# A change to a kernel

A Trainium2 kernel in raw Bass. Each change is traced through the code before it is run; then its result is given, and at the end why.

## The inputs

From the reference program:

~~~python
kernel_name = 'mk_seq_postln_d2_jaxref_r8_7fea7b'
~~~

The reference program's inputs, by name, type and shape:

~~~text
L0_attn_x: float32 [8, 256, 256]
L0_attn_in_proj_w: float32 [768, 256]
L0_attn_in_proj_b: float32 [768]
L0_attn_short_w: float32 [768, 1, 3]
L0_attn_short_b: float32 [768]
L0_attn_mlp_w0: float32 [64, 3]
L0_attn_mlp_b0: float32 [64]
L0_attn_sin_freq: float32 [1, 64]
L0_attn_mlp_w1: float32 [64, 64]
L0_attn_mlp_b1: float32 [64]
L0_attn_mlp_w2: float32 [64, 64]
L0_attn_mlp_b2: float32 [64]
L0_attn_mlp_w3: float32 [256, 64]
L0_attn_filter_bias: float32 [256]
L0_attn_out_proj_w: float32 [256, 256]
L0_attn_out_proj_b: float32 [256]
L0_ffn_W1: float32 [1024, 256]
L0_ffn_W2: float32 [256, 1024]
L0_ffn_W3: float32 [1024, 256]
L1_attn_Wq: float32 [256, 256]
L1_attn_Wk: float32 [256, 64]
L1_attn_Wv: float32 [256, 64]
L1_attn_Wo: float32 [256, 256]
L1_ffn_w_gate: float32 [256, 64]
L1_ffn_w_shared_up: float32 [256, 128]
L1_ffn_w_shared_down: float32 [64, 256]
L1_ffn_w_up: float32 [64, 256, 64]
L1_ffn_w_down: float32 [64, 32, 256]
~~~

## The kernel

This version passes the check below. Parts that the changes do not touch are left out, as marked.

~~~python
from contextlib import ExitStack
import concourse.bass as bass
from concourse import mybir
F32 = mybir.dt.float32
F32R = mybir.dt.float32r
BF16 = mybir.dt.bfloat16
U32 = mybir.dt.uint32
I32 = mybir.dt.int32
ALU = mybir.AluOpType
ACT = mybir.ActivationFunctionType
AX_X = mybir.AxisListType.X
P = 128
NB, L, D = 8, 256, 256
TOK = NB * L
LT = L // P
# ... lines 16 to 26 left out
ET = E // EPT
# ... lines 28 to 37 left out
CODE, GATE, DEST = D, D + 8, D + 14
RW = D + 20
# ... lines 40 to 43 left out
XBUF, YBUF, KBUF = 6, 3, 4
MATS = ["cos_t", "msin_t", "cos_w", "msin_w", "icos", "imsin", "sumsel", "tri", "had"]
def mixed_kernel(nc, x, xT, w_in, conv, mlp, w_out, b_out, w1, w3, w2, wqv, wo, wgate, ident_in, mats, decay, wexp,
                 out):
    with ExitStack() as ctx:
        layers_memory = ExitStack()
        def sb(name, shape, dt=F32):
            return layers_memory.enter_context(nc.sbuf_tensor(name, shape, dt))
# ... lines 52 to 58 left out
        xtok = keep_sb("xtok", [P, NB * LT, D])
# ... lines 60 to 73 left out
        before = keep_sb("before", [P, E], BF16)
        onesb = keep_sb("onesb", [P, P], BF16)
        trib = keep_sb("trib", [P, P], BF16)
        send = keep_sb("send", [P, LT, RW])
# ... lines 78 to 81 left out
        dests_both = keep_sb("dests", [P, 2, LT, TOPK])
        dests, dests_step = dests_both[:, 0, :, :], dests_both[:, 1, :, :]
# ... lines 84 to 87 left out
        lnC = keep_sb("lnC", [P, LT, D])
        lnC_in = keep_sb("lnC_in", [P, LT, D])
        ident_sb = keep_sb("ident_sb", [P, P])
        win = sb("win", [P, DT, 3 * D])
        u = sb("u", [P, CH, L + 2])
        uc = sb("uc", [P, CH, L])
# ... lines 94 to 100 stand in the diff
        lnA, lnA_in = sb("lnA", [P, LT, D]), sb("lnA_in", [P, LT, D])
        wout = sb("wout", [P, DT, D])
        w2_sb = sb("w2_sb", [P, HT, D])
        w13hi = sb("w13hi", [P, 2, DT, HID], F32R)
        w13raw = lent("w13raw", [P, 2, DT, HID])
        w13lo = sb("w13lo", [P, 2, DT, HID], F32R)
        x1hi = sb("x1hi", [P, DT, L], F32R)
        x1lo = sb("x1lo", [P, DT, L], F32R)
        th = sb("th", [P, 2, L])
        hT = sb("hT", [P, HT, L])
        lnB, lnB_in = sb("lnB", [P, LT, D]), sb("lnB_in", [P, LT, D])
        decay_sb, taps = lnB, lnB_in
        mats_sb = sb("mats_sb", [P, len(MATS), P])
        mat = {name: mats_sb[:, n, :] for n, name in enumerate(MATS)}
        conv_sb = sb("conv_sb", [P, 5 * CH])
        bin_sb, sw, sbias = conv_sb[:, 0:CH], conv_sb[:, CH:4 * CH].rearrange("p (k c) -> p k c", k=3), \
            conv_sb[:, 4 * CH:5 * CH]
        bias2 = sb("bias2", [P, CH])
        store_c = lent("store_c", [P, 2 * HT * D])
        qpad = sb("qpad", [P, LT, HQ, 4, DH], F32R)
        sb("store_c_rest", [P, HT * D])
# ... lines 122 to 124 left out
        bout = send[:, 0, 0:D]
        slot_int, own_int, dest_int = x3s[:, 0, 0:E].bitcast(I32), x3s[:, 0, E:2 * E].bitcast(I32), \
            x3s[:, 1, 0:LT * TOPK].bitcast(I32)
        wqv_sb = sb("wqv_sb", [P, DT, QV])
        wo_sb = sb("wo_sb", [P, DT, D])
        rms_eps = sb("rms_eps", [P, HQ + HKV])
# ... lines 131 to 145 left out
        x2T = sb("x2T", [P, DT, L])
        ms = sb("ms", [P, LT, HQ + HKV])
        rs = sb("rs", [P, LT, HQ + HKV])
        kpad = sb("kpad", [P, LT, HKV, 4, DH], F32R)
        identr = sb("identr", [P, P], F32R)
        vaug = sb("vaug", [P, LT, HKV, 32])
        QT = sb("QT", [P, HKV, 2, L], F32R)
        KT = sb("KT", [P, HKV, L], F32R)
        yT = sb("yT", [P, G, L])
        ynT = yT[:, 0:DT, :]
        rden = sb("rden", [P, LT, G, HKV])
        store_q = sb("store_q", [P, LT * G * P])
# ... lines 158 to 177 left out
        back = wex[:, 0:ET, :].rearrange("p (n t a) w -> p n t (a w)", n=KBUF, t=LT)
# ... lines 179 to 188 left out
        s_zero, s_sent, s_wex = sem("s_zero"), sem("s_sent"), sem("s_wex")
# ... lines 190 to 194 left out
        i_dve, i_pool, i_pe, i_act = (sem("i_" + n) for n in ("dve", "pool", "pe", "act"))
        i_w13hi, i_w13 = sem("i_w13hi"), sem("i_w13")
        i_w2 = sem("i_w2")
        i_w2pe = sem("i_w2pe")
        i_w2done = sem("i_w2done")
        i_bias2 = sem("i_bias2")
        i_zero = sem("i_zero")
        i_ids = sem("i_ids")
# ... lines 203 to 209 stand in the diff
                   g_mt h_up h_th h_v h_g h_h g_tr g_xa g_xb g_up g_th g_g g_h g_dn g_ya g_yb
                   e_pe e_half e_p e_sum e_acc e_st e_var e_pow e_rstd e_ln""".split()
        S = {n: sem(n) for n in names}
        class Chain:
            def __init__(self, eng, s, per=None):
                self.eng, self.s, self.per, self.n = eng, s, per, 0
# ... lines 216 to 219 left out
            def link(self, ins):
                self.n += 1
                ins.then_inc(self.s, 1)
            def settle(self):
                self.eng.wait_ge(self.s, self.n if self.per is None else self.b * self.per + self.n)
        def at(eng, name, b, k, per):
            eng.wait_ge(S[name], b * per + k)
        def ago(eng, name, b, k, per):
            if not (isinstance(b, int) and b == 0):
                eng.wait_ge(S[name], (b - 1) * per + k)
        def hold():
            nc.vector.memset(scratch[:, :], 0.0)
        def tiles(b):
            return bass.ds(b * LT, LT)
        def toks(b):
            return bass.ds(b * L, L)
# ... lines 236 to 253 stand in the diff
                    n = {"F": 0, "H": 0, "A": a, "B": b, "C": c, "R": r, "S": s, "T": r}[step[0]]
                    if n is not None and step in steps:
                        steps[step](n)
            turn(0, None, None, None, None, FIRST)
            if after_first:
                after_first()
            turn(1, 0, None, None)
            turn(2, 1, 0, None)
            turn(3, 2, 1, 0)
# ... lines 263 to 269 stand in the diff
                eng.wait_ge(s_sent, b * 16 * LT * TOPK)
        def first_two_through(eng):
            at(eng, "a_kept", NB - 1, 1, 1)
            at(eng, "b_kept", NB - 1, 1, 1)
            at(eng, "b_x2T", NB - 1, 1, 1)
        def at_first(b):
            return isinstance(b, int) and b == 0
        block = ctx.enter_context(nc.Block())
        @block.sync
        def _(sp):
# ... lines 280 to 296 left out
            zero = send[:, LT - 1, :]
            sp.dma_start(xdisp.rearrange("(p r) w -> p r w", p=P),
                         zero.unsqueeze(1).broadcast_to([P, NSLOT // P, RW])).then_inc(s_zero, 16)
            sp.dma_start(routed.rearrange("(p r) w -> p r w", p=P),
                         zero[:, 0:D].unsqueeze(1).broadcast_to([P, TOK * TOPK // P, D])).then_inc(s_zero, 16)
# ... lines 302 to 304 left out
            sp.wait_ge(s_sent, NB * 16 * LT * TOPK)
# ... lines 306 to 312 left out
            for b in range(NB):
# ... lines 314 to 317 left out
                sp.dma_start(back[:, b % KBUF, :, :], rows).then_inc(s_back[b % KBUF], 16)
            for n in range(2):
                sp.wait_ge(s_out[n], 16 * (NB // 2))
        @block.scalar
        def _(act):
# ... lines 323 to 327 left out
            def f_sine(k):
                act.wait_ge(i_dve, 6 * (k + 1))
# ... lines 330 to 334 left out
            def a_u(b, part):
                at(act, "a_full", b, part + 1, 9)
                ago(act, "a_yx" if part == 2 else "a_vT", b, 1, 1)
# ... lines 338 to 347 left out
            def a_spec(b, k):
# ... lines 349 to 351 left out
                nc.scalar.activation((Vr, Vi)[k][:, :, :], halves(bank[0]), ACT.Copy)\
                    .then_inc(S[("a_Vr", "a_Vi")[k]], 1)
# ... lines 354 to 357 left out
            def b_th(b, h):
# ... lines 359 to 361 left out
                else:
                    ago(act, "b_g", b, h + 7, 8)
                nc.scalar.activation(th[:, h % 2, :], bank[1 + h % 2][:, 0:L], ACT.Tanh, scale=0.5)\
                    .then_inc(S["b_th"], 1)
            def b_x2T(b):
                at(act, "b_full", b, 10, 10)
                ago(act, "c_qv", b, 1, 1)
                nc.scalar.activation(x2T[:, :, :], halves(bank[2]), ACT.Copy).then_inc(S["b_x2T"], 1)
            def c_sq(b):
                at(act, "c_qv", b, 1, 1)
                ago(act, "c_ssum", b, 1, 1)
# ... lines 373 to 375 left out
                ago(act, "c_pv", b, 4, 4)
# ... lines 377 to 382 left out
            def c_qtc(b):
                at(act, "c_qt", b, 1, 1)
                ago(act, "c_s", b, 8, 8)
# ... lines 386 to 389 left out
            def c_exp(b, n):
                if n >= 2:
                    at(act, "c_pv", b, n - 1, 4)
                else:
                    ago(act, "c_pv", b, n + 3, 4)
# ... lines 395 to 413 left out
            def r_copies(b):
                at(act, "r_ln", b, 2, 2)
                sent_before(act, b)
                act.wait_ge(s_zero, 32)
                nc.scalar.activation(send[:, :, 0:D], lnC[:, :, :], ACT.Copy).then_inc(S["c_copy"], 1)
            def c_sc(b):
                at(act, "c_lg", b, 1, 1)
                ago(act, "c_pick", b, 1, 1)
                nc.scalar.activation(rep[:, :, :], bank[5][:, 0:LT * E].rearrange("p (t e) -> p t e", t=LT),
                                     ACT.Tanh, scale=0.5).then_inc(S["c_sc"], 1)
            def h_act(r):
                if r == 0:
                    first_two_through(act)
                at(act, "h_up", r, 1, 1)
                ago(act, "h_h", r, 1, 1)
                nc.scalar.activation(gshared[:, :], bank[r % 2][0:HS, :], ACT.Tanh, scale=0.5).then_inc(S["h_th"], 1)
                nc.scalar.activation(vshared[:, :], bank[r % 2][HS:2 * HS, :], ACT.Copy).then_inc(S["h_v"], 1)
            steps = {**{f"F.{k}": lambda _, k=k: f_sine(k) for k in range(3)}, "A.u0": lambda b: a_u(b, 0),
# ... lines 432 to 438 stand in the diff
            steps.update({f"F.{6 + q}": lambda _, q=q: w13_upper(q) for q in range(2)})
            layers(act, steps)
            def g_half(j):
                act.wait_ge(S["g_tr"], 2 * j + 1)
                if j >= 2:
                    act.wait_ge(S["g_up"], j - 1)
# ... lines 445 to 468 left out
            for b in range(NB):
# ... lines 470 to 472 left out
        def _(pe):
            mm, tr = nc.tensor.matmul, nc.tensor.transpose
            ident = ident_sb[:, :]
            def f_pe(k):
# ... lines 477 to 479 left out
                elif k < 3:
                    pe.wait_ge(i_act, k)
                    mm(bank[3][0:FO, 0:L], (m1, m2)[k - 1], hf, start=True, stop=True).then_inc(i_pe, 1)
                elif k == 3:
# ... lines 484 to 487 left out
                else:
                    pe.wait_ge(i_dve, 20)
                    pe.wait_ge(s_mat, 32)
                    for q, (first, wide) in enumerate((("cos_t", "cos_w"), ("msin_t", "msin_w"))):
                        view = halves(bank[1 + q])
                        mm(view[:, 0, :], mat[first], taps[:, 0, :], start=True, stop=True)
                        mm(view[:, 1, :], mat[first], taps[:, 1, :], start=True, stop=False)
# ... lines 495 to 504 left out
            def a_u(b, part):
                a_wait(b, part)
                if at_first(b) and part == 0:
# ... lines 508 to 513 left out
                last.then_inc(S["a_full"], 1)
# ... lines 515 to 518 left out
            def a_vT(b):
# ... lines 520 to 526 left out
                last.then_inc(S["a_full"], 1)
            def a_dft(b, k):
# ... lines 529 to 532 left out
                last.then_inc(S["a_full"], 1)
            def a_idft(b):
                a_wait(b, 6)
                at(pe, "a_Yr", b, 1, 1)
                at(pe, "a_Yi", b, 1, 1)
                for m in range(DT):
                    for t in range(LT):
                        o = halves(bank[0])[:, m, t * P:(t + 1) * P]
                        mm(o, Yr[:, t, m * P:(m + 1) * P], mat["icos"], start=True, stop=False)
                        last = mm(o, Yi[:, t, m * P:(m + 1) * P], mat["imsin"], start=False, stop=True)
                last.then_inc(S["a_full"], 1)
            def a_out(b):
                a_wait(b, 7)
                at(pe, "a_yx", b, 1, 1)
                if at_first(b):
# ... lines 548 to 552 left out
                last.then_inc(S["a_full"], 1)
            def turn_rows(dst, src, b, normed):
                for t in range(LT):
                    at(pe, normed, b, t + 1, 2)
                    for m in range(DT):
                        last = tr(halves(dst)[:, m, t * P:(t + 1) * P], src[:, t, m * P:(m + 1) * P], ident)
                return last
            def a_tr(b):
                a_wait(b, 8)
                turn_rows(bank[0], lnA, b, "a_ln").then_inc(S["a_full"], 1)
            def b_up(b, h):
                if h == 0:
                    at(pe, "a_x1T", b, 1, 1)
                if h >= 2:
                    at(pe, "b_h", b, h - 1, 8)
                elif h == 0:
                    ago(pe, "b_free", b, 1, 1)
                else:
                    ago(pe, "b_x2T", b, 1, 1)
# ... lines 572 to 576 left out
                last.then_inc(S["b_full"], 1)
            def b_down(b, part):
                t, hidden = part // 2, range(part % 2 * HT // 2, (part % 2 + 1) * HT // 2)
                at(pe, "b_h", b, HT - 1 if part == 0 else HT, 8)
                if part == 0 and at_first(b):
# ... lines 582 to 585 left out
                if part == 2 * LT - 1:
                    last.then_inc(S["b_full"], 1)
            def b_tr(b):
                at(pe, "b_h", b, HT, 8)
                turn_rows(bank[2], lnB, b, "b_ln").then_inc(S["b_full"], 1)
            def c_qv(b):
                at(pe, "b_x2T", b, 1, 1)
                ago(pe, "c_yn", b, 2, 2)
                for t in range(LT):
                    for c in range(DT):
                        last = mm(bank[3 + t][:, 0:QV], x2T[:, c, t * P:(t + 1) * P], wqv_sb[:, c, :],
                                  start=c == 0, stop=c == DT - 1)
                last.then_inc(S["c_qv"], 1)
# ... lines 599 to 605 stand in the diff
                       qpad[:, t, 2 * n:2 * n + 2, :, :].rearrange("p h s d -> p (h s d)"), identr[:, :],
                       start=True, stop=True)
                at(pe, "c_q", b, 1, 2)
                for n in (0, 1, 4, 5, 6, 7):
                    turn_heads(n, 0)
                at(pe, "c_q", b, 2, 2)
# ... lines 612 to 621 left out
            def c_s(b, n):
# ... lines 623 to 625 left out
                for i in range(4):
# ... lines 627 to 630 left out
                    elif n and i % 2 == 0:
# ... lines 632 to 645 left out
            def c_den(b):
                at(pe, "c_y", b, 2, 2)
                at(pe, "c_p", b, 8, 8)
                for t in range(LT):
                    for g in range(G):
                        last = tr(bank[3 + t][:, g * P:(g + 1) * P], yT[:, g, t * P:(t + 1) * P], ident)
                last.then_inc(S["c_den"], 1)
            def c_back(b):
                for t in range(LT):
                    at(pe, "c_yn", b, t + 1, 2)
                    for m in range(DT):
                        last = tr(halves(bank[6])[:, m, t * P:(t + 1) * P], ytok[:, t, m * P:(m + 1) * P], ident)
# ... lines 658 to 665 left out
            def c_tr(b):
                at(pe, "c_wod", b, 1, 1)
                turn_rows(bank[5], lnC, b, "r_ln").then_inc(S["c_tr"], 1)
# ... lines 669 to 697 left out
            steps = {**{f"F.{k}": lambda _, k=k: f_pe(k) for k in range(5)}, "A.u0": lambda b: a_u(b, 0),
# ... lines 699 to 766 left out
        def _(dve):
# ... lines 768 to 772 left out
            V.tensor_tensor(bias2[:, :], bin_sb, sw[:, 2, :], ALU.mult).then_inc(i_bias2, 1)
            dve.wait_ge(i_bias2, 2)
            V.tensor_tensor(bias2[:, :], bias2[:, :], sbias, ALU.add).then_inc(i_bias2, 1)
            dve.wait_ge(s_filt, 32)
            def f_argument(k):
                dve.wait_ge(i_pe, k + 1)
                setup.link(V.tensor_scalar(arg, bank[3][0:FO, 0:L], mb[:, k:k + 1], mb[:, 3:4], ALU.add, ALU.mult))
                setup.settle()
                setup.link(V.tensor_scalar(turns, arg, 1.0 / TWO_PI, ROUND, ALU.mult, ALU.add))
                setup.settle()
                setup.link(V.tensor_scalar(turns, turns, ROUND, None, ALU.subtract))
                setup.settle()
                for part in (TWO_PI_HI, TWO_PI_LO):
                    setup.link(V.scalar_tensor_tensor(out=arg, in0=turns, scalar=-part, in1=arg,
                                                      op0=ALU.mult, op1=ALU.add))
                    setup.settle()
                setup.link(V.tensor_scalar(arg, arg, PI_SAFE, -PI_SAFE, ALU.min, ALU.max))
            def f_taps():
                dve.wait_ge(i_pe, 4)
                setup.link(V.tensor_tensor(taps[:, :, :], halves(bank[3]), decay_sb[:, :, :], ALU.mult))
                setup.settle()
                setup.link(V.tensor_tensor(taps[0:1, 0, :], taps[0:1, 0, :], fb, ALU.add))
            def f_spectra():
                dve.wait_ge(i_pe, 5)
                setup.link(V.tensor_copy(Kr[:, :, :], halves(bank[1])))
                setup.link(V.tensor_copy(Ki[:, :, :], halves(bank[2])))
                setup.settle()
            f_steps = {"F.0": lambda _: f_argument(0), "F.1": lambda _: f_argument(1), "F.2": lambda _: f_argument(2),
                       "F.3": lambda _: f_taps(), "F.4": lambda _: f_spectra()}
            def w13_rest(q):
                dve.wait_ge(i_w13hi, q + 1)
                V.tensor_tensor(w13lo[:, q, :, :], w13raw[:, q, :, :], w13hi[:, q, :, :].bitcast(F32), ALU.subtract)\
# ... lines 805 to 810 left out
            chains = {k: Chain(dve, S[k.lower() + "_dve"]) for k in "ABCR"}
            def stats(key, b, rows):
                ch, k = chains[key], key.lower()
                for t in range(LT):
                    ch.link(V.bn_stats(stat[key][:, t, :], rows[:, t, :]))
                ch.settle()
# ... lines 817 to 820 left out
            def norm(key, b, rows, normed):
                k = key.lower()
                at(dve, k + "_rstd", b, 1, 1)
                for t in range(LT):
                    V.tensor_scalar(normed[:, t, :], rows[:, t, :], mv[key][:, t, 0:1], rstd[key][:, t:t + 1],
                                    ALU.subtract, ALU.mult).then_inc(S[k + "_ln"], 1)
            def a_conv(b, part):
                ch = chains["A"]
                if part == 0:
                    ch.begin(b)
                at(dve, "a_u", b, part + 1, 3)
                for q in range(2):
                    m = 4 - 2 * part + q
                    ch.link(V.scalar_tensor_tensor(out=uc[:, m, :], in0=u[:, m, 1:L + 1], scalar=sw[:, 1, m:m + 1],
                                                   in1=uc[:, m, :], op0=ALU.mult, op1=ALU.add))
                ch.settle()
                for q in range(2):
                    m = 4 - 2 * part + q
                    ins = V.scalar_tensor_tensor(out=uc[:, m, :], in0=u[:, m, 0:L], scalar=sw[:, 0, m:m + 1],
                                                 in1=uc[:, m, :], op0=ALU.mult, op1=ALU.add)
                    if q == 0:
                        ch.link(ins)
                ins.then_inc(S["a_conv"], 1)
                if part == 1:
# ... lines 845 to 867 stand in the diff
                V.tensor_tensor(yx[:, :, :], halves(bank[0]), uc[:, 0:2, :], ALU.mult).then_inc(S["a_yx"], 1)
            def a_ln(b):
                at(dve, "a_full", b, 8, 9)
                if isinstance(b, int) and b < 2:
                    dve.wait_ge(i_bout, b + 1)
                V.tensor_tensor(lnA_in[:, :, :], halves(bank[0]), xtok[:, tiles(b), :],
                                ALU.add).then_inc(S["a_free"], 1)
                at(dve, "a_free", b, 1, 1)
                stats("A", b, lnA_in)
            def a_ln2(b):
                ago(dve, "a_full", b, 9, 9)
                ago(dve, "a_kept", b, 1, 1)
                norm("A", b, lnA_in, lnA)
            def a_x1lo(b):
                at(dve, "a_x1hi", b, 1, 1)
                V.tensor_tensor(x1lo[:, :, :], halves(bank[0]), x1hi[:, :, :].bitcast(F32), ALU.subtract)\
                    .then_inc(S["a_x1T"], 1)
            def b_h(b, h):
                ch = chains["B"]
                if h == 0:
                    ch.begin(b)
                    ago(dve, "b_full", b, 9, 10)
                at(dve, "b_th", b, h + 1, 8)
                o = halves(bank[1 + h % 2])
                V.scalar_tensor_tensor(out=hT[:, h, :], in0=th[:, h % 2, :], scalar=1.0, in1=o[:, 0, :],
                                       op0=ALU.add, op1=ALU.mult).then_inc(S["b_g"], 1)
                at(dve, "b_g", b, h + 1, 8)
                V.tensor_tensor(hT[:, h, :], hT[:, h, :], o[:, 1, :], ALU.mult).then_inc(S["b_h"], 1)
            def b_ln(b):
                at(dve, "b_full", b, 9, 10)
                at(dve, "a_kept", b, 1, 1)
                V.tensor_tensor(lnB_in[:, :, :], halves(bank[1]), xtok[:, tiles(b), :], ALU.add)\
                    .then_inc(S["b_free"], 1)
                at(dve, "b_free", b, 1, 1)
                stats("B", b, lnB_in)
            def b_ln2(b):
                ago(dve, "b_full", b, 10, 10)
                ago(dve, "b_kept", b, 1, 1)
                norm("B", b, lnB_in, lnB)
            def c_q(b):
                ch = chains["C"]
                ch.begin(b)
                at(dve, "c_sq", b, 1, 1)
                if at_first(b):
                    dve.wait_ge(i_pads, 1)
                ago(dve, "c_rs", b, 2, 2)
                V.tensor_reduce(ms[:, :, :], sq[:, :, :].rearrange("p t (h d) -> p t h d", d=DH), AX_X, ALU.add)\
                    .then_inc(S["c_ms"], 1)
            def c_split(b):
                ch = chains["C"]
                at(dve, "c_v", b, 1, 1)
                ago(dve, "c_qt", b, 1, 1)
                for t in range(LT):
                    at(dve, "c_rs", b, t + 1, 2)
                    for n, dst, lo in ((HQ, qn[:, t, :], 0), (HKV, kn[:, t, :], HQ)):
                        heads = bank[3 + t][:, lo * DH:(lo + n) * DH].rearrange("p (h d) -> p h d", d=DH)
                        ch.link(V.tensor_tensor(dst.rearrange("p (h d) -> p h d", d=DH), heads,
                                                rs[:, t, lo:lo + n].unsqueeze(2).broadcast_to([P, n, DH]), ALU.mult))
                    ch.settle()
                    q = qn[:, t, :].rearrange("p (h d) -> p h d", d=DH)
                    k = kn[:, t, :].rearrange("p (h d) -> p h d", d=DH)
                    for s in (0, 2):
                        ch.link(V.tensor_copy(kpad[:, t, :, s, :], k))
                    ch.link(V.tensor_copy(qpad[:, t, :, 0:2, :], q.unsqueeze(2).broadcast_to([P, HQ, 2, DH])))
                    ch.settle()
                    V.tensor_tensor(kpad[:, t, :, 1, :], k, kpad[:, t, :, 0, :].bitcast(F32), ALU.subtract)
                    V.tensor_tensor(qpad[:, t, :, 2:4, :], q.unsqueeze(2).broadcast_to([P, HQ, 2, DH]),
                                    qpad[:, t, :, 0:2, :].bitcast(F32), ALU.subtract).then_inc(S["c_q"], 1)
# ... lines 936 to 942 left out
            def c_y(b, p):
                at(dve, "c_pv", b, 2 * p + 2, 4)
                if p == 0:
                    ago(dve, "c_wo", b, 1, 1)
                V.tensor_copy(yT[:, 2 * p:2 * p + 2, :], halves(bank[7])).then_inc(S["c_y"], 1)
            def c_rden(b):
# ... lines 949 to 953 left out
                for t in range(LT):
                    V.tensor_tensor(ytok[:, t, :].rearrange("p (n d) -> p n d", d=DH), heads[:, t, :, 0:DH],
                                    rden[:, t, :, :].rearrange("p g h -> p (g h)").unsqueeze(2)
                                    .broadcast_to([P, HQ, DH]), ALU.mult).then_inc(S["c_yn"], 1)
            def c_ln(b):
                at(dve, "c_ss", b, 1, 1)
                ago(dve, "c_rms", b, 1, 1)
                V.tensor_reduce(ssq[:, :], sq[:, :, 0:D], AX_X, ALU.add).then_inc(S["c_ssum"], 1)
            def r_ln(b):
                ch = chains["R"]
# ... lines 964 to 966 left out
                for t in range(LT):
                    row = xtok[:, bass.ds(b * LT + t, 1), :].rearrange("p o d -> p (o d)")
                    last = V.scalar_tensor_tensor(out=lnC_in[:, t, :], in0=halves(bank[5])[:, t, :],
                                                  scalar=rms[:, t:t + 1], in1=row,
                                                  op0=ALU.mult, op1=ALU.add)
                    if t == 0:
                        ch.link(last)
                last.then_inc(S["c_wod"], 1)
                ch.settle()
                at(dve, "c_wod", b, 1, 1)
                stats("R", b, lnC_in)
            def r_ln2(b):
                ago(dve, "c_tr", b, 1, 1)
                ago(dve, "r_kept", b, 1, 1)
                ago(dve, "c_copy", b, 1, 1)
                norm("R", b, lnC_in, lnC)
            def c_route(b):
                ch = chains["R"]
                at(dve, "c_sc", b, 1, 1)
                ch.link(V.tensor_scalar(sc[:, :, :], rep[:, :, :], 0.5, 0.5, ALU.mult, ALU.add))
                ch.settle()
                hold()
                for t in range(LT):
                    ch.link(V.max(top[:, t, :], sc[:, t, :]))
                ch.settle()
                ch.link(V.tensor_reduce(tsum[:, :], top[:, :, 0:TOPK], AX_X, ALU.add))
                ch.link(V.memset(top[:, :, TOPK:8], -1.0))
                ch.settle()
                hold()
                for t in range(LT):
                    ch.link(V.match_replace(rep[:, t, :], top[:, t, :], sc[:, t, :], -2.0))
                ch.settle()
                ago(dve, "c_before", b, 1, 1)
                ago(dve, "c_pos", b, 1, 1)
                V.tensor_tensor(picked[:, :, :], rep[:, :, :], sc[:, :, :], ALU.not_equal).then_inc(S["c_pick"], 1)
                ch.link(V.reciprocal(tsum[:, :], tsum[:, :]))
                at(dve, "c_pick", b, 1, 1)
                ch.link(V.tensor_tensor(sc[:, :, :], sc[:, :, :], picked[:, :, :], ALU.mult))
                ch.settle()
            def c_slots(b):
                ch = chains["R"]
# ... lines 1008 to 1016 stand in the diff
                ch.link(V.tensor_tensor(key[:, :, :], slot_base[:, :].unsqueeze(1).broadcast_to([P, LT, E]), pos,
# ... lines 1018 to 1024 stand in the diff
                ch.settle()
                for t in range(LT):
                    ch.link(V.tensor_scalar(kept[:, t, :], kept[:, t, :], tsum[:, t:t + 1], 0.5, ALU.mult, ALU.mult))
                ch.link(V.tensor_scalar(slots[:, :, :], codes, -1.0, float(NSLOT), ALU.mult, ALU.add))
                ch.settle()
                spare = lnC_in[:, :, :].rearrange("p t (n e) -> p (t n) e", e=E)
                for t in range(LT):
                    for k in range(TOPK):
                        n = t * TOPK + k
                        if n == 8:
                            ch.link(last)
                            ch.settle()
                        last = V.scalar_tensor_tensor(out=spare[:, n % 8, :], in0=key[:, t, :], scalar=codes[:, t, k:k + 1],
                                                      in1=kept[:, t, :], op0=ALU.is_equal, op1=ALU.mult,
                                                      accum_out=send[:, t, GATE + k:GATE + k + 1])
                last.then_inc(S["c_slot"], 1)
            def h_dve(r):
                if r == 0:
                    first_two_through(dve)
                at(dve, "h_th", r, 1, 1)
                at(dve, "h_v", r, 1, 1)
                h = hshared[:, r * RTOK:(r + 1) * RTOK]
                V.scalar_tensor_tensor(out=gshared[:, :], in0=gshared[:, :], scalar=1.0, in1=bank[r % 2][0:HS, :],
                                       op0=ALU.add, op1=ALU.mult).then_inc(S["h_g"], 1)
                at(dve, "h_g", r, 1, 1)
# ... lines 1050 to 1059 stand in the diff
            layers(dve, steps, w2_back)
            def g_half(j):
                dve.wait_ge(S["g_tr"], 2 * j + 2)
                if j >= 2:
                    dve.wait_ge(S["g_up"], j - 1)
                V.tensor_copy(gxT[:, j % 2, 1, :], bank[3][:, :]).then_inc(S["g_xb"], 1)
            def g_meta(j):
                dve.wait_ge(s_gx[j % XBUF], 16 * (j // XBUF + 1))
                row = gx[:, j % XBUF, :, :]
                V.tensor_tensor(mine[:, j, :, :], row[:, :, CODE:CODE + TOPK], own[:, j * EPT:(j + 1) * EPT].unsqueeze(2)
                                .broadcast_to([P, EPT, TOPK]), ALU.is_equal).then_inc(S["g_mt"], 1)
                dve.wait_ge(S["g_mt"], 4 * j + 1)
                V.tensor_tensor(both[:, j, :, :, :], row[:, :, GATE:RW].rearrange("p e (q k) -> p e q k", q=2),
                                mine[:, j, :, :].unsqueeze(2).broadcast_to([P, EPT, 2, TOPK]), ALU.mult)\
                    .then_inc(S["g_mt"], 1)
                dve.wait_ge(S["g_mt"], 4 * j + 2)
                V.tensor_reduce(gate_dest[:, j, :, :], both[:, j, :, :, :], AX_X, ALU.add).then_inc(S["g_mt"], 1)
                dve.wait_ge(S["g_mt"], 4 * j + 3)
                V.tensor_scalar(where[:, j, :], gate_dest[:, j, :, 1], float(NOWHERE), None, ALU.add)\
                    .then_inc(S["g_mt"], 1)
            def g_hidden(j):
# ... lines 1081 to 1084 left out
                V.scalar_tensor_tensor(out=h, in0=gth[:, j % 2, :], scalar=1.0, in1=bank[j % 2][:, 0:CAP],
                                       op0=ALU.add, op1=ALU.mult).then_inc(S["g_g"], 1)
                dve.wait_ge(S["g_g"], j + 1)
                V.tensor_tensor(h, h, bank[j % 2][:, CAP:2 * CAP], ALU.mult).then_inc(S["g_h"], 1)
            def g_rows(j):
# ... lines 1090 to 1092 left out
                for i in (2, 3):
                    last = V.tensor_scalar(gy[:, j % YBUF, i, :], bank[4 + i][:, 0:D],
                                           gate_dest[:, j, i, 0:1], None, ALU.mult)
# ... lines 1096 to 1106 left out
            def e_sum(b):
                if b >= 2:
                    at(dve, "e_ln", b - 2, LT, LT)
                for t in range(LT):
                    n = b * LT + t
                    dve.wait_ge(S["e_pe"], n + 1)
                    V.tensor_tensor(lnE_in[:, b % 2, t, :], bank[n % 4][:, 0:D], xtok[:, n, :], ALU.add)\
# ... lines 1114 to 1116 left out
                V.tensor_tensor(lnE_in[:, b % 2, :, :], lnE_in[:, b % 2, :, :], half[:, b % 2, :, :], ALU.add)\
# ... lines 1118 to 1127 left out
            def e_norm(b):
# ... lines 1129 to 1131 left out
                for t in range(LT):
                    V.tensor_scalar(lnE[:, b % 2, t, :], lnE_in[:, b % 2, t, :], mvE[:, b % 2, t, 0:1],
                                    rstdE[:, b % 2, t:t + 1], ALU.subtract, ALU.mult).then_inc(S["e_ln"], 1)
            for b in range(NB):
# ... lines 1136 to 1138 left out
            e_norm(NB - 1)
        @block.gpsimd
        def _(pool):
# ... lines 1142 to 1147 left out
            Gp.memset(send[:, LT - 1, :], 0.0).then_inc(i_zero, 1)
            Gp.memset(dests_step[:, :, :], float(L * TOPK))
# ... lines 1150 to 1156 left out
            Gp.tensor_copy(dests[:, :, :].rearrange("p t k -> p (t k)"), dest_int[:, :]).then_inc(i_ids, 1)
# ... lines 1158 to 1164 left out
            def with_bias(some):
                pool.wait_ge(s_x, 32)
                for t in some:
                    last = Gp.tensor_tensor(out=xtok[:, t, :], in0=xtok[:, t, :], in1=bout[:, :], op=ALU.add)
                last.then_inc(i_bout, 1)
            def w2_across():
                pool.wait_ge(s_w2l, 16)
                src, dst = w2_sb, w2_tmp
                for n, step in enumerate((1, 2, 4)):
                    s = src[:, :, :].rearrange("p (o two i) d -> p o two i d", two=2, i=step)
                    d = dst[:, :, :].rearrange("p (o two i) d -> p o two i d", two=2, i=step)
                    for o in range(HT // (2 * step)):
                        Gp.tensor_tensor(out=d[:, o, 0], in0=s[:, o, 0], in1=s[:, o, 1], op=ALU.add)
                        last = Gp.tensor_tensor(out=d[:, o, 1], in0=s[:, o, 0], in1=s[:, o, 1], op=ALU.subtract)
# ... lines 1179 to 1182 left out
            def rstd_of(key, b):
                k = key.lower()
                at(pool, k + "_var", b, 1, 1)
                ago(pool, k + "_ln", b, 2, 2)
                Gp.tensor_tensor(out=rstd[key][:, :], in0=mv[key][:, :, 1], in1=ln_eps[:, :], op=ALU.add)\
                    .then_inc(S[k + "_pool"], 1)
                at(pool, k + "_pool", b, 1, 1)
                Gp.tensor_tensor(out=rstd[key][:, :], in0=rstd[key][:, :], in1=mhalf[:, 0:LT], op=ALU.pow)\
                    .then_inc(S[k + "_rstd"], 1)
            def keep(key, b, src):
# ... lines 1193 to 1220 stand in the diff
                keep("B", b, lnB)
            def c_rs(b):
                at(pool, "c_ms", b, 1, 1)
                ago(pool, "c_q", b, 2, 2)
                for t in range(LT):
                    last = Gp.tensor_tensor(out=rs[:, t, :], in0=ms[:, t, :], in1=rms_eps[:, :], op=ALU.add)
# ... lines 1227 to 1231 left out
            def c_rows(b):
                at(pool, "c_ssum", b, 1, 1)
                ago(pool, "c_wod", b, 1, 1)
                Gp.tensor_tensor(out=rms[:, :], in0=ssq[:, :], in1=rms_eps[:, 0:LT], op=ALU.add)\
# ... lines 1236 to 1238 left out
            def r_rows(b):
                keep("R", b, lnC)
            def c_before(b):
                at(pool, "c_pos", b, 1, 1)
                Gp.tensor_tensor(out=before[:, :], in0=before[:, :], in1=picked[:, 0, :], op=ALU.add)\
                    .then_inc(S["c_cnt"], 1)
                at(pool, "c_cnt", b, 1, 1)
                Gp.tensor_tensor(out=before[:, :], in0=before[:, :], in1=picked[:, 1, :], op=ALU.add)\
                    .then_inc(S["c_before"], 1)
            def r_send(b):
                at(pool, "c_slot", b, 1, 1)
                at(pool, "c_copy", b, 1, 1)
                goes = send[:, :, DEST:DEST + TOPK]
                Gp.tensor_tensor(out=goes, in0=dests[:, :, :], in1=dests_step[:, :, :], op=ALU.add)\
                    .then_inc(S["c_ids"], 1)
                at(pool, "c_ids", b, 1, 1)
                Gp.tensor_tensor(out=dests[:, :, :], in0=dests[:, :, :], in1=dests_step[:, :, :], op=ALU.add)
                for t in range(LT):
                    for k in range(TOPK):
                        Gp.indirect_dma_start(
# ... lines 1259 to 1265 stand in the diff
            steps["F.5"] = lambda _: with_bias(range(LT))
            layers(pool, steps, lambda: with_bias(range(LT, NB * LT)))
            for j in range(GROUPS):
                pool.wait_ge(S["g_ya"], j + 1)
                pool.wait_ge(S["g_yb"], j + 1)
                pool.wait_ge(S["g_mt"], 4 * j + 4)
# ... lines 1272 to 1276 left out
            def e_half(b):
                pool.wait_ge(s_back[b % KBUF], 16 * (b // KBUF + 1))
                ago(pool, "e_acc", b, 0, 1)
                k = TOPK // 2
                rows = [back[:, b % KBUF, :, n * D:(n + 1) * D] for n in range(k, TOPK)]
                Gp.tensor_tensor(out=half[:, b % 2, :, :], in0=rows[0], in1=rows[1], op=ALU.add)\
                    .then_inc(S["e_p"], 1)
                at(pool, "e_p", b, 1, 1)
                Gp.tensor_tensor(out=half[:, b % 2, :, :], in0=half[:, b % 2, :, :], in1=rows[2], op=ALU.add)\
                    .then_inc(S["e_half"], 1)
            def e_power(b):
                at(pool, "e_var", b, 1, 1)
                Gp.tensor_tensor(out=rstdE[:, b % 2, :], in0=mvE[:, b % 2, :, 1], in1=ln_eps[:, :], op=ALU.add)\
# ... lines 1290 to 1293 left out
            for b in range(NB):
# ... lines 1295 to 1297 left out
            e_power(NB - 1)
def kernel(**inputs):
# ... lines 1300 to 1324 left out
    laid = {
        "x": rows(x), "xT": rows(x.T),
        "w_in": rows(v["L0_attn_in_proj_w"].T),
        "conv": np.concatenate([v["L0_attn_in_proj_b"].reshape(CH, P).T] +
                               [v["L0_attn_short_w"].reshape(CH, P, 3)[:, :, k].T for k in range(3)] +
                               [v["L0_attn_short_b"].reshape(CH, P).T], axis=1),
        "w_out": rows(v["L0_attn_out_proj_w"].T), "b_out": np.broadcast_to(v["L0_attn_out_proj_b"], (P, D)),
        "w1": rows(v["L0_ffn_W1"].T), "w3": rows(v["L0_ffn_W3"].T), "w2": rows(v["L0_ffn_W2"].T),
# ... lines 1333 to 1343 left out
    square = {
# ... lines 1345 to 1350 left out
    pos = np.linspace(0.0, 1.0, L, dtype=np.float32)
# ... lines 1352 to 1378 left out
~~~

## The check

Each version is built for the chip and then run in the instruction-level simulator with its race detector on. The run must end, and the outputs must be finite and agree with the reference within bounds. A version can fail by a data race, a semaphore race, a deadlock, NaN or inf, wrong values, a read of memory that it has not written, or a refusal by the build. The simulator fills memory that was never written with NaN and refuses most reads of bytes that still belong to an earlier tile. The race detector takes semaphore waits and drains, with what follows from them, as order. Queue order serves between TensorE's matmuls and transposes, except in the row-tile case below; on another engine it does not order a compute instruction's write after an earlier compute instruction's read, whatever the distance. It also counts as data races, when nothing orders them, two engines on one PSUM bank and 32-partition quadrant, reads included; two matmuls from different row tiles of one tiling mode into one bank and quadrant; and two Pool instructions in which different Q7 cores both read or both write the same 16 partitions, the cores being counted from each operand's start partition. A wait on an engine's compute instruction covers its earlier compute instructions. Most reads of SBUF or PSUM bytes last written under another tensor's name are refused, padding included.

## Change 1, to the kernel above

~~~diff
--- before.py
+++ after.py
@@ -94,7 +94,7 @@
         vT = sb("vT", [P, DT, L])
         vtok, Yr, Yi = (sb(n, [P, LT, D]) for n in ("vtok", "Yr", "Yi"))
         Vr, Vi = uc[:, 2:4, :], uc[:, 4:6, :]
-        pr = [sb(f"pr{n}", [P, LT, D]) for n in range(4)]
+        pr = [sb(f"pr{n}", [P, LT, D]) for n in range(3)]
         Kr = sb("Kr", [P, 2, D])
         Ki = sb("Ki", [P, 2, D])
         yx = pr[0]
@@ -203,7 +203,7 @@
         i_pads = sem("i_pads")
         i_bout = sem("i_bout")
         names = """a_full a_free a_u a_conv a_vT a_vtok a_Vr a_Yr a_Yi a_yx a_ln a_x1hi a_x1T a_dve a_pool a_var
-                   a_rstd a_kept a_Vi a_pool2 b_full b_free b_th b_g b_h b_ln b_x2T b_dve b_pool b_var b_rstd
+                   a_rstd a_kept a_Vi b_full b_free b_th b_g b_h b_ln b_x2T b_dve b_pool b_var b_rstd
                    b_kept c_qv c_sq c_ms c_rs c_q c_v c_qt c_qtc c_ktc c_s c_p c_pv c_y c_den c_ssum c_yn c_wo c_ss
                    c_rms c_wod c_tr c_x3 c_dve c_pool r_pool r_var r_rstd r_kept r_ln c_lg c_sc c_pick c_pos c_key
                    c_slot c_copy c_ids c_before c_cnt r_dve c_rden c_back c_ynT
@@ -236,18 +236,18 @@
         def halves(t):
             return t.rearrange("p (a n) -> p a n", a=2)
         ORDER = """R.ln1 R.ln2 A.u0 B.up0 C.qv A.u1 R.tr B.up1 A.u2 R.logit B.up2 B.up3 C.q A.vT B.up4
-                   B.up5 A.real C.qt A.imag S.send B.up6 C.s0 B.up7 C.s1 C.p0 C.s2 R.route B.down0 B.down1
+                   B.up5 A.real C.qt A.imag S.send B.up6 C.s0 B.up7 C.s1 A.mix C.p0 C.s2 R.route B.down0 B.down1
                    A.back C.p1 A.out C.s3 C.p2 C.p3 A.ln1 A.ln2 B.down2 C.den B.down3 B.ln1 C.spread
-                   B.ln2 A.tr R.pos C.out0 C.out1 C.square B.tr""".split()
-        FIRST = """F.0 A.u0 F.1 F.2 A.u1 F.3 A.u2 A.vT F.4 A.real F.5 F.6 A.imag A.back A.out A.ln1
+                   B.ln2 A.tr R.pos R.slot C.out0 C.out1 C.square B.tr""".split()
+        FIRST = """F.0 A.u0 F.1 F.2 A.u1 F.3 A.u2 A.vT F.4 A.real F.5 F.6 A.imag A.mix A.back A.out A.ln1
                    A.ln2 A.tr F.7""".split()
         LAST_BUT_ONE = """R.ln1 B.up0 C.qv B.up1 B.up2 B.up3 R.ln2 S.send R.tr R.logit C.q B.up4 C.qt B.up5
                           B.up6 C.s0 C.s1 C.p0 C.s2 R.route B.up7 B.down0 B.down1 C.p1 C.s3 C.p2 C.p3
-                          C.den B.down2 B.down3 C.spread B.ln1 R.pos C.out0 C.out1 B.ln2 C.square
-                          T.send B.tr""".split()
-        LAST = """R.ln1 C.qv R.ln2 R.tr R.logit C.q R.route C.qt C.s0 H.0 C.s1 C.p0 C.s2 H.1 C.p1 C.s3 C.p2 C.p3
-                  C.den C.spread R.pos T.send H.2 C.out0 C.out1 C.square""".split()
-        LAST_ROUTING = "R.ln1 R.ln2 R.tr R.logit R.route R.pos T.send H.3".split()
+                          C.den B.down2 B.down3 C.spread B.ln1 R.pos R.slot C.out0 C.out1 B.ln2 C.square
+                          B.tr""".split()
+        LAST = """R.ln1 C.qv R.ln2 R.tr R.logit R.route R.pos C.q S.send H.0 C.qt C.s0 C.s1 C.p0 C.s2 H.1 C.p1 R.slot
+                  T.send C.s3 C.p2 C.p3 C.den C.spread H.2 C.out0 C.out1 C.square""".split()
+        LAST_ROUTING = "R.ln1 R.ln2 R.tr R.logit R.route R.pos R.slot T.send H.3".split()
         def layers(eng, steps, after_first=None):
             def turn(a, b, c, r, s=None, order=ORDER):
                 for step in order:
@@ -263,7 +263,7 @@
             with eng.Fori(4, NB) as i:
                 turn(i, i - 1, i - 2, i - 3, i - 4)
             turn(None, NB - 1, NB - 2, NB - 3, NB - 4, LAST_BUT_ONE)
-            turn(None, None, NB - 1, NB - 2, None, LAST)
+            turn(None, None, NB - 1, NB - 2, NB - 3, LAST)
             turn(None, None, None, NB - 1, None, LAST_ROUTING)
         def sent_before(eng, b):
             if not (isinstance(b, int) and b == 0):
@@ -432,7 +432,7 @@
                      "A.u1": lambda b: a_u(b, 1), "A.u2": lambda b: a_u(b, 2), "A.vT": a_vtok,
                      "A.real": lambda b: a_spec(b, 0), "A.imag": lambda b: a_spec(b, 1), "A.tr": a_x1T,
                      "B.tr": b_x2T, "C.qv": c_sq, "C.qt": c_qtc, "C.spread": c_ynT, "C.square": c_ss, "R.tr": c_x3,
-                     "R.logit": c_sc, "R.pos": r_copies,
+                     "R.logit": c_sc, "R.slot": r_copies,
                      **{f"H.{r}": lambda _, r=r: h_act(r) for r in range(ROUNDS)},
                      **{f"B.up{h}": lambda b, h=h: b_th(b, h) for h in range(HT)},
                      **{f"C.s{n}": lambda b, n=n: c_exp(b, n) for n in range(4)}}
@@ -599,7 +599,9 @@
             def c_qt(b):
                 at(pe, "c_v", b, 1, 1)
                 ago(pe, "c_sc", b, 1, 1)
-                if not isinstance(b, int) or b >= 2:
+                if isinstance(b, int) and b == NB - 1:
+                    at(pe, "c_key", b, 0, 1)
+                elif not isinstance(b, int) or b >= 2:
                     at(pe, "c_key", b, -1, 1)
                 def turn_heads(n, t):
                     mm(halves(bank[3 + n // 2])[:, n % 2, t * P:(t + 1) * P],
@@ -845,23 +847,27 @@
                     ch.settle()
                     at(dve, "a_conv", b, 2, 3)
                     V.tensor_tensor(vT[:, :, :], uc[:, 4:6, :], uc[:, 2:4, :], ALU.mult).then_inc(S["a_vT"], 1)
+            def spectrum(b, out, first, second, op):
+                ch = chains["A"]
+                ch.link(V.tensor_tensor(pr[0][:, :, :], Kr[:, :, :], first[:, 0:1, :].broadcast_to([P, LT, D]),
+                                        ALU.mult))
+                ch.link(V.tensor_tensor(pr[1][:, :, :], Ki[:, :, :], second[:, 0:1, :].broadcast_to([P, LT, D]),
+                                        ALU.mult))
+                ch.link(V.tensor_tensor(pr[2][:, 0, :], Kr[:, 0, :], first[:, 1, :], ALU.mult))
+                ch.link(V.tensor_tensor(pr[2][:, 1, :], Ki[:, 0, :], second[:, 1, :], ALU.mult))
+                ch.settle()
+                ch.link(V.tensor_tensor(out[:, :, :], pr[0][:, :, :], pr[1][:, :, :], op))
+                ch.link(V.tensor_tensor(pr[2][:, 0, :], pr[2][:, 0, :], pr[2][:, 1, :], op))
+                ch.settle()
+                return V.tensor_tensor(out[:, 1, :], out[:, 1, :], pr[2][:, 0, :], ALU.add)
             def a_Yr(b):
-                ch = chains["A"]
                 at(dve, "a_Vr", b, 1, 1)
                 at(dve, "a_Vi", b, 1, 1)
                 ago(dve, "a_full", b, 7, 9)
-                for blk in range(2):
-                    ch.link(V.tensor_tensor(pr[0][:, blk, :], Kr[:, blk, :], Vr[:, 0, :], ALU.mult))
-                    ch.link(V.tensor_tensor(pr[1][:, blk, :], Ki[:, blk, :], Vi[:, 0, :], ALU.mult))
-                ch.settle()
-                ch.link(V.tensor_tensor(Yr[:, :, :], pr[0][:, :, :], pr[1][:, :, :], ALU.subtract))
-                ch.settle()
-                ch.link(V.tensor_tensor(pr[0][:, 0, :], Kr[:, 0, :], Vr[:, 1, :], ALU.mult))
-                ch.link(V.tensor_tensor(pr[1][:, 0, :], Ki[:, 0, :], Vi[:, 1, :], ALU.mult))
-                ch.settle()
-                ch.link(V.tensor_tensor(Yr[:, 1, :], Yr[:, 1, :], pr[0][:, 0, :], ALU.add))
-                ch.settle()
-                V.tensor_tensor(Yr[:, 1, :], Yr[:, 1, :], pr[1][:, 0, :], ALU.subtract).then_inc(S["a_Yr"], 1)
+                spectrum(b, Yr, Vr, Vi, ALU.subtract).then_inc(S["a_Yr"], 1)
+            def a_Yi(b):
+                at(dve, "a_Yr", b, 1, 1)
+                spectrum(b, Yi, Vi, Vr, ALU.add).then_inc(S["a_Yi"], 1)
             def a_yx(b):
                 at(dve, "a_full", b, 7, 9)
                 at(dve, "a_conv", b, 3, 3)
@@ -1008,9 +1014,6 @@
                 at(dve, "c_pos", b, 1, 1)
                 if at_first(b):
                     dve.wait_ge(i_ids, 2)
-                    dve.wait_ge(s_zero, 32)
-                sent_before(dve, b)
-                codes = send[:, :, CODE:CODE + 8]
                 pos = bank[7][:, 0:LT * E].rearrange("p (t e) -> p t e", t=LT)
                 ch.link(V.scalar_tensor_tensor(out=kept[:, :, :], in0=pos, scalar=float(CAP), in1=picked[:, :, :],
                                                op0=ALU.is_lt, op1=ALU.mult))
@@ -1018,7 +1021,13 @@
                                         ALU.subtract))
                 ch.settle()
                 V.tensor_tensor(key[:, :, :], key[:, :, :], kept[:, :, :], ALU.mult).then_inc(S["c_key"], 1)
+            def r_message(b):
+                ch = chains["R"]
                 at(dve, "c_key", b, 1, 1)
+                if at_first(b):
+                    dve.wait_ge(s_zero, 32)
+                sent_before(dve, b)
+                codes = send[:, :, CODE:CODE + 8]
                 ch.link(V.tensor_tensor(kept[:, :, :], kept[:, :, :], sc[:, :, :], ALU.mult))
                 for t in range(LT):
                     ch.link(V.max(codes[:, t, :], key[:, t, :]))
@@ -1050,10 +1059,10 @@
                 V.scalar_tensor_tensor(out=h, in0=gshared[:, :], scalar=0.5, in1=vshared[:, :],
                                        op0=ALU.mult, op1=ALU.mult).then_inc(S["h_h"], 1)
             steps = {**f_steps, "A.u0": lambda b: a_conv(b, 0), "A.u1": lambda b: a_conv(b, 1),
-                     "A.u2": lambda b: a_conv(b, 2), "A.imag": a_Yr, "A.back": a_yx, "A.ln1": a_ln, "A.ln2": a_ln2,
+                     "A.u2": lambda b: a_conv(b, 2), "A.imag": a_Yr, "A.mix": a_Yi, "A.back": a_yx, "A.ln1": a_ln, "A.ln2": a_ln2,
                      "A.tr": a_x1lo, "B.ln1": b_ln, "B.ln2": b_ln2, "C.qv": c_q, "C.q": c_split, "C.qt": c_ktc,
                      "C.p1": lambda b: c_y(b, 0), "C.p3": lambda b: c_y(b, 1), "C.den": c_rden,
-                     "C.square": c_ln, "R.ln1": r_ln, "R.ln2": r_ln2, "R.route": c_route, "R.pos": c_slots,
+                     "C.square": c_ln, "R.ln1": r_ln, "R.ln2": r_ln2, "R.route": c_route, "R.pos": c_slots, "R.slot": r_message,
                      **{f"H.{r}": lambda _, r=r: h_dve(r) for r in range(ROUNDS)},
                      **{f"B.up{h}": lambda b, h=h: b_h(b, h) for h in range(HT)}}
             steps.update({f"F.{6 + q}": lambda _, q=q: w13_rest(q) for q in range(2)})
@@ -1193,28 +1202,6 @@
                 k = key.lower()
                 at(pool, k + "_ln", b, 2, 2)
                 Gp.tensor_copy(xtok[:, tiles(b), :], src[:, :, :]).then_inc(S[k + "_kept"], 1)
-            def a_Yi(b):
-                at(pool, "a_Vi", b, 1, 1)
-                if at_first(b):
-                    pool.wait_ge(i_dve, 22)
-                ago(pool, "a_full", b, 7, 9)
-                for blk in range(2):
-                    Gp.tensor_tensor(out=pr[2][:, blk, :], in0=Kr[:, blk, :], in1=Vi[:, 0, :], op=ALU.mult)
-                    last = Gp.tensor_tensor(out=pr[3][:, blk, :], in0=Ki[:, blk, :], in1=Vr[:, 0, :], op=ALU.mult)
-                last.then_inc(S["a_pool2"], 1)
-                at(pool, "a_pool2", b, 1, 4)
-                Gp.tensor_tensor(out=Yi[:, :, :], in0=pr[2][:, :, :], in1=pr[3][:, :, :], op=ALU.add)\
-                    .then_inc(S["a_pool2"], 1)
-                at(pool, "a_pool2", b, 2, 4)
-                Gp.tensor_tensor(out=pr[2][:, 0, :], in0=Kr[:, 0, :], in1=Vi[:, 1, :], op=ALU.mult)
-                Gp.tensor_tensor(out=pr[3][:, 0, :], in0=Ki[:, 0, :], in1=Vr[:, 1, :], op=ALU.mult)\
-                    .then_inc(S["a_pool2"], 1)
-                at(pool, "a_pool2", b, 3, 4)
-                Gp.tensor_tensor(out=Yi[:, 1, :], in0=Yi[:, 1, :], in1=pr[2][:, 0, :], op=ALU.add)\
-                    .then_inc(S["a_pool2"], 1)
-                at(pool, "a_pool2", b, 4, 4)
-                Gp.tensor_tensor(out=Yi[:, 1, :], in0=Yi[:, 1, :], in1=pr[3][:, 0, :], op=ALU.add)\
-                    .then_inc(S["a_Yi"], 1)
             def a_rows(b):
                 keep("A", b, lnA)
             def b_rows(b):
@@ -1259,7 +1246,7 @@
                             out=xdisp, out_offset=bass.IndirectOffsetOnAxis(ap=slots[:, t, k:k + 1], axis=0),
                             in_=send[:, t, :], in_offset=None, bounds_check=NSLOT - 1, oob_is_err=False)\
                             .then_inc(s_sent, 16)
-            steps = {"A.imag": a_Yi, "A.ln1": lambda b: rstd_of("A", b), "A.ln2": a_rows,
+            steps = {"A.ln1": lambda b: rstd_of("A", b), "A.ln2": a_rows,
                      "B.ln1": lambda b: rstd_of("B", b), "B.ln2": b_rows, "C.qv": c_rs, "C.square": c_rows,
                      "R.ln1": lambda b: rstd_of("R", b), "R.ln2": r_rows,
                      "R.pos": c_before, "S.send": r_send, "T.send": r_send}
~~~

### Trace

1. Hunks in order.
 - `pr` shrinks from four [P, LT, D] tiles to three, 2 KiB less per partition; `yx = pr[0]` stays.
 - The name `a_pool2` goes.
 - ORDER and FIRST gain `A.mix`. A new step `R.slot` follows `R.pos`. LAST is rearranged, and `T.send` leaves LAST_BUT_ONE.
 - The LAST turn passes `NB - 3` as `s`.
 - Act: `r_copies` moves to `R.slot`.
 - PE `c_qt`: for b == NB - 1 it waits `c_key` at b instead of b - 1.
 - DVE: `spectrum` serves `a_Yr` and `a_Yi`, touching `pr[0..2]`, Kr, Ki, Vr, Vi, Yr and Yi.
 - DVE: `c_slots` is cut after `c_key`; `r_message` holds the rest, with the `s_zero` and `sent_before` waits.
 - DVE table: `A.mix` and `R.slot` are added.
 - Pool: `a_Yi` and its table entry go.

2. Arithmetic of `spectrum`. For Yr, first=Vr, second=Vi and op is subtract. `pr[0]` holds Kr[blk]·Vr[0] and `pr[1]` holds Ki[blk]·Vi[0] for both blocks. `pr[2][:,0]` is Kr[0]·Vr[1] and `pr[2][:,1]` is Ki[0]·Vi[1]. Out is pr0 − pr1, and out[1] gains Kr0·Vr1 − Ki0·Vi1. The old code added the first term and subtracted the second, so this is equal up to rounding. For Yi, first=Vi, second=Vr and op is add: Kr·Vi + Ki·Vr, plus Kr0·Vi1 + Ki0·Vr1 in block 1. This matches the removed Pool body. The broadcast is a step-0 middle dimension of an SBUF input with all 128 partitions, which is legal, and both inputs start in partition 0.

3. Does `spectrum` order its own DVE accesses? The four products are linked, then `ch.settle()`. The two combinations are linked, then settled. The last add signals `a_Yr` or `a_Yi`. The Trainium skill's Vector engine page warns that a DRAIN does not make same-engine read-after-write safe; each dependent pair here has a semaphore wait. `a_Yi` starts with `at(dve, "a_Yr", b, 1, 1)`, which covers all earlier reads of `pr[0..2]` before they are rewritten. Closed.

4. Is `pr[0]`, which is also `yx`, safe? `a_yx(b)` writes it after `a_Yi(b)`. The reader of `pr[0]` there was settled, and `at(dve, "a_full", b, 7, 9)` follows. `a_Yr(b+1)` overwrites it while PE `a_out(b)` may still read. DVE has by then passed `a_ln(b)`'s `at(dve, "a_full", b, 8, 9)`, which is `a_out`'s signal. Closed.

5. Yi reuse against PE `a_idft(b-1)`: `a_Yi` no longer waits `a_full` itself. `a_Yr(b)`, before it on the same queue, holds `ago(dve, "a_full", b, 7, 9)`, and signal 7 is `a_idft`'s. Kr and Ki: Pool waited `i_dve` 22, while on DVE `f_spectra` ends with `setup.settle()` before `A.imag`. Vr and Vi: `a_Yr` waits both `a_Vr` and `a_Vi`.

6. Vi is `uc[:, 4:6, :]`, which Act rewrites in `a_u(b+1, 0)`, and the visible ago there is only `a_vT`. Can Act overwrite before `a_Yi(b)` has read? Act also waits `at(act, "a_full", b, part + 1, 9)`. PE gives that signal in `a_u(b+1)`, queued after `a_idft(b)`, whose `at(pe, "a_Yi", b, 1, 1)` must have been met. That closes it, for Vr too.

7. Chain A counts. The begin body is left out, but FIRST and ORDER each contain `A.imag` and `A.mix` exactly once for each A turn, so the links per batch are constant (6 per spectrum). No branch inside depends on b. Chain R has `c_slots` plus `r_message` once per R turn, also constant.

8. `A.mix` position: in ORDER it sits after `B.up7` and `C.s1` and before `A.back`. DVE runs `a_Yr`, `b_h` 6 and 7, `a_Yi`. PE reaches `a_idft` only after `B.down1`, needing `a_Yi`. DVE's `b_h` needs PE up7 and Act th, both ahead of `A.back` in ORDER. No cycle.

9. Sends per batch. Turn 3 has s None. Turns 4 to 7 send 0 to 3, LAST_BUT_ONE sends s=4, LAST sends s=5 by `S.send` and r=6 by `T.send`, and LAST_ROUTING sends r=7. All eight go, in order, once each, so `dests` steps correctly.

10. `send`, `slots` and gates in LAST. `R.route` and `R.pos` for r=6 now run before `S.send` of batch 5. Do they overwrite what that send reads? `c_slots(6)` writes only `kept` and `key`; codes, slots and gates are written in `r_message(6)` after `sent_before(dve, 6)`, i.e. `s_sent` ≥ 6·192 = 1152 (with 2·6 DMAs of 16). `r_copies(6)` has the same wait. Pool reaches `S.send(5)` after `c_before(6)`, which needs only `c_pos(6)`. `r_send(5)` needs `c_slot` and `c_copy` at 6, given in LAST_BUT_ONE. No deadlock.

11. Can `s_sent` be met by mixed increments? `T.send(6)` waits `c_slot` 7 and `c_copy` 7, both signalled only after 1152 was seen, so batch 6's DMAs are not yet in flight. `T.send(7)` has the same guard at 1344. Closed.

12. `lnC` reuse: `r_ln2(6)` waits `c_copy` ≥ 6, given by `R.slot(5)` in the previous turn. `r_ln2(7)` waits 7, given by `R.slot(6)` in LAST. Both precede on Act's queue.

13. Bank 7. `c_slots` reads pos from it. In LAST, R.pos(6) on PE now precedes C.p0(7). An earlier user, `c_y(6)`, is ordered by `c_den(6)`'s `at(pe, "c_y", b, 2, 2)` on PE in the turn before. Then `c_qt(7)` waits `c_key` ≥ 7, exactly R.pos(6)'s signal, and DVE gives it before `C.q`. A middle trip, turn 5: c=3 waits `c_key` ≥ 2, and turn 4 processed r=1, giving 2. LAST_BUT_ONE: c=6 waits 5, turn 7 had r=4. Matching. The waits of PE's pos step are left out; if it waited for batch b+1's `c_y` it would hang, but nothing printed says so.

14. LAST on DVE: `c_slots(6)`, `c_split(7)`, H.0, `c_ktc`, H.1, `c_y`, `r_message(6)`. `r_message` begins with `at(dve, "c_key", b, 1, 1)`, so `key` is complete and readers of `kept` are done. `picked`, `sc` and `tsum` are not rewritten until `c_route(7)`. `spare = lnC_in` is free, since `norm("R")`'s reads come before `c_key` on DVE. H.0 uses bank 0, and `first_two_through` still gates it; the move before `C.qt` touches no bank of 3 to 6.

15. First R batch: `send` rows are zero sources. `r_message(0)` waits `s_zero` 32 before codes, and gates come later in it. `slot_base` still waits `i_ids` 2 in `c_slots`. DEST columns on Pool follow `c_slot`. Closed.

16. Memory. Removing `pr3` shifts every later `sb` by 2 KiB. What later-phase tensors overlay is left out, so an early weight load could meet another region; nothing printed shows it. No printed line uses `pr[3]` or `a_pool2` any more.

17. Weighing. No printed line gives a fault. The riskiest new access is `r_message(6)` writing `send` and `slots` while batch 5's messages may be moving in LAST; `sent_before(dve, b)` closes it. The second is `a_Yi`'s late read of Vi, closed by PE's wait on `a_Yi` before the next `a_full`. Residual doubt lies in the unprinted overlay and in the waits of PE's pos step. The forecast is a pass.

Verdict before the run: it passes the check (chance of passing: 77 in 100).

### Result

The version failed with a data race.

~~~text
RaceCondition: Single-core race (core 0)
READ(dests) without proper synchronization with prior op WRITE(dests) which is Pool instruction #254, but this READ is only synchronized with Pool instructions through #253.
Prior Instruction I-5502 :  PL TensorTensor wait:S[c_ids]>=6 out=[dt.float32@dests_set:[[24, 128], [1, 12]]] in=[dt.float32@dests_set:[[24, 128], [1, 12]], dt.float32@dests_set+12:[[24, 128], [1, 12]]] op=AluOpType.add 
Current Instruction I-5541 :  PL TensorTensor wait:S[c_copy]>=7 out=[dt.float32@send_set+270:[[552, 128], [276, 2], [1, 6]]] in=[dt.float32@dests_set:[[24, 128], [1, 12]], dt.float32@dests_set+12:[[24, 128], [1, 12]]] op=AluOpType.add  update:S[c_ids]++1
~~~

## Trying a fix

The message sets two Pool instructions of `r_send` against each other. The prior one, with `c_ids` >= 6, is batch 5's `dests` update; the current one, with `c_copy` >= 7, is batch 6's write of `goes`, which reads `dests`. The update is #254 and carries no increment; #253 is the `c_ids` add before it. Batch 5's sends prove only #253. Elsewhere `rstd_of("R")` comes between two sends, and its `r_pool` wait covers the update. The new LAST puts `S.send` and `T.send` in one turn, with none of Pool's other steps between them, so that cover is gone. A repair must make Pool wait for the update itself. A semaphore of its own, waited right after the update, serves every batch, leaves the `c_ids` counts alone and needs no wait for zero in the loop.

~~~diff
--- before.py
+++ after.py
@@ -207,5 +207,5 @@
                    b_kept c_qv c_sq c_ms c_rs c_q c_v c_qt c_qtc c_ktc c_s c_p c_pv c_y c_den c_ssum c_yn c_wo c_ss
                    c_rms c_wod c_tr c_x3 c_dve c_pool r_pool r_var r_rstd r_kept r_ln c_lg c_sc c_pick c_pos c_key
-                   c_slot c_copy c_ids c_before c_cnt r_dve c_rden c_back c_ynT
+                   c_slot c_copy c_ids c_step c_before c_cnt r_dve c_rden c_back c_ynT
                    g_mt h_up h_th h_v h_g h_h g_tr g_xa g_xb g_up g_th g_g g_h g_dn g_ya g_yb
                    e_pe e_half e_p e_sum e_acc e_st e_var e_pow e_rstd e_ln""".split()
@@ -1240,5 +1240,7 @@
                     .then_inc(S["c_ids"], 1)
                 at(pool, "c_ids", b, 1, 1)
-                Gp.tensor_tensor(out=dests[:, :, :], in0=dests[:, :, :], in1=dests_step[:, :, :], op=ALU.add)
+                Gp.tensor_tensor(out=dests[:, :, :], in0=dests[:, :, :], in1=dests_step[:, :, :], op=ALU.add)\
+                    .then_inc(S["c_step"], 1)
+                at(pool, "c_step", b, 1, 1)
                 for t in range(LT):
                     for k in range(TOPK):
~~~

Each batch's update raises `c_step` once, and Pool waits for b + 1 before it issues the sends, so batch 6's read of `dests` follows the write. The increment needs no other engine, so the wait cannot deadlock. `c_step` takes the place of the removed `a_pool2`, so the semaphore total is that of the passing kernel. The remaining risk is a second fault in LAST or later that this race stopped the run from reaching; the printed waits show none. Chance of passing: 87 in 100.

The patched version passed the check.

The run confirms that `dests` is now ordered from one send to the next, and it shows no second fault; the patched version was not run on a chip. The patch cures the reported race but orders more than needed: in every batch the sends wait for an update that they do not read, so that overlap is given up. "A repair must make Pool wait for the update itself" is too strict: waiting on a later Pool compute instruction covers it too.

## Why change 1 failed

The deciding rule is the check's own: a wait on an engine's compute instruction covers its earlier compute instructions, and Pool's queue order alone does not complete a write for a later read.

In the passing kernel `R.pos` lay between every two sends. `c_before` waits there on its own `c_cnt`, which covers the step add of the previous `r_send`. The change moved that wait in front of both sends of the new LAST.

On a chip, likely only the checker objects. Both operands start at partition 0, so each core reads its own partitions. The Trainium skill's GPSIMD page starts a core's next instruction after its share of the last, and its stale-read warning concerns different cores. The twelve DMAs of the earlier send also complete in between.

The trace in hindsight. Step 9 went wrong: "All eight go, in order, once each, so `dests` steps correctly." It checked program order and took that as enough for a value carried from one Pool instruction to another in the next batch. Step 11 had the pair in hand, listed `c_slot` 7 and `c_copy` 7, and closed only the `s_sent` count. Neither asked which wait completes the last compute instruction of the previous `r_send`.

The printed code showed it. `Gp.tensor_tensor(out=dests[:, :, :], ...)` in `r_send` has no `then_inc`. Reading LAST against Pool's table of steps leaves nothing between `S.send` and `T.send`.

Step 10 examined this reordering for `send` and `slots` but not for `dests`. Its figures recount correctly: 16·2·6 = 192 per batch, 1152 for six. Step 17's "No printed line gives a fault" was therefore false too, and its residual doubt was placed in unprinted lines while the missing increment was in print.

To carry over. When a schedule change brings two calls of one step next to each other on an engine other than TensorE, find, for every state-carrying instruction, the wait or explicit drain that covers it, such as a wait on its own increment or on that of a later compute instruction of the engine, because an intervening step's self-wait may have been its only cover.
